# A change to a kernel

A Trainium2 kernel in Tile. Each change is traced through the code before it is run; then its result is given, and at the end why.

## The inputs

From the reference program:

~~~python
kernel_name = 'mk_gnn_preln_d4_gnn_r8_ff2d4a'
~~~

The reference program's inputs, by name, type and shape:

~~~text
x: float32 [6250, 128]
src: int32 [100000]
dst: int32 [100000]
edge_attr_32: float32 [100000, 32]
edge_attr_4: float32 [100000, 4]
edge_weight: float32 [100000]
edge_weight_n2: float32 [100000]
L0_gnn_ln_gamma: float32 [128]
L0_gnn_ln_beta: float32 [128]
L0_gnn_W_in: float32 [128, 128]
L0_gnn_b_in: float32 [128]
L0_gnn_W_u: float32 [128, 8]
L0_gnn_b_u: float32 [8]
L0_gnn_W_v: float32 [128, 8]
L0_gnn_W_ff: float32 [128, 128]
L0_gnn_b_ff: float32 [128]
L1_gnn_W: float32 [128, 128]
L1_gnn_b: float32 [128]
L1_gnn_gamma: float32 [128]
L1_gnn_beta: float32 [128]
L2_gnn_W1: float32 [128, 128]
L2_gnn_as1: float32 [128]
L2_gnn_ad1: float32 [128]
L2_gnn_b1: float32 [128]
L2_gnn_W2: float32 [128, 128]
L2_gnn_as2: float32 [128]
L2_gnn_ad2: float32 [128]
L2_gnn_b2: float32 [128]
L3_gnn_rad_W1: float32 [32, 128]
L3_gnn_rad_b1: float32 [128]
L3_gnn_rad_W2: float32 [128, 128]
L3_gnn_rad_b2: float32 [128]
L3_gnn_sph_W1: float32 [4, 128]
L3_gnn_sph_b1: float32 [128]
L3_gnn_sph_W2: float32 [128, 128]
L3_gnn_sph_b2: float32 [128]
L3_gnn_Wq: float32 [4, 32, 32]
L3_gnn_Wk: float32 [4, 32, 32]
L3_gnn_Wv: float32 [4, 32, 32]
~~~

## The kernel

This version passes the check below. Parts that the changes do not touch are left out, as marked.

~~~python
from contextlib import ExitStack
import concourse.bass as bass
import concourse.tile as tile
from concourse import mybir
from concourse._compat import with_exitstack
from concourse.masks import make_identity
F32 = mybir.dt.float32
BF16 = mybir.dt.bfloat16
F16 = mybir.dt.float16
I32 = mybir.dt.int32
U16 = mybir.dt.uint16
AF = mybir.ActivationFunctionType
# ... lines 13 to 15 left out
PSUM = bass.MemoryType.PSUM
DRAM = bass.MemoryType.DRAM
N, D, E = 6250, 128, 100000
BL, NB = 125, 50
EP, EC = 125, 800
T = 840
SP, CH = 120, 7
SC = CH * 128
SLOTS = T * 128
KL, KS = 60, 4
KE = 100
NH, HD = 8, 16
# ... lines 28 to 35 left out
def floor_(k, pool, y, shape, name):
# ... lines 37 to 43 left out
    nc.vector.tensor_scalar(up, up, 1.0, None, op0=ALU.is_ge)
    nc.vector.tensor_tensor(f, f, up, op=ALU.add)
    return f
def block_of(k, pool, ids, name):
    y = pool.tile([EP, EC], F32, name=name + "_y")
    k.nc.vector.tensor_scalar(y, ids, 0.5, 1.0 / BL, op0=ALU.add, op1=ALU.mult)
    return floor_(k, pool, y, [EP, EC], name)
def sorted_positions(k, pool, digit, bins, in_tiles, first, name):
# ... lines 52 to 54 left out
    count = pool.tile([EP, bins], F32, name=name + "_n")
    for b in range(bins):
        eq = pool.tile([EP, EC], BF16, name=name + "_eq", bufs=2)
        nc.vector.tensor_scalar(eq, d, float(b), None, op0=ALU.is_equal, op1=ALU.add,
                                accum_out=count[:, b:b + 1])
    base = pool.tile([EP, bins], F32, name=name + "_base")
    total = pool.tile([EP, bins], F32, name=name + "_tot")
    with tc.tile_pool(name=name + "_ps", bufs=1, space=PSUM) as ps:
        before = ps.tile([EP, bins], F32, name=name + "_pb")
        nc.tensor.matmul(before, lhsT=k.below[:EP, :EP], rhs=count, start=True, stop=True)
        nc.vector.tensor_copy(base, before)
        whole = ps.tile([EP, bins], F32, name=name + "_pt")
        nc.tensor.matmul(whole, lhsT=k.ones[:EP, :EP], rhs=count, start=True, stop=True)
# ... lines 68 to 73 left out
    nc.vector.tensor_tensor_scan(ends, k.ones[:EP, :bins], total, 0.0, op0=ALU.mult, op1=ALU.add)
    begins = pool.tile([EP, bins], F32, name=name + "_beg")
    nc.vector.tensor_tensor(begins, ends, total, op=ALU.subtract)
    nc.vector.tensor_scalar(begins, begins, 128.0 if in_tiles else 1.0, float(first) - 1.0,
                            op0=ALU.mult, op1=ALU.add)
    nc.vector.tensor_tensor(base, base, begins, op=ALU.add)
# ... lines 80 to 83 left out
    for b in range(bins):
        eq = pool.tile([EP, EC], BF16, name=name + "_eq", bufs=2)
        nc.vector.tensor_scalar(eq, d, float(b), None, op0=ALU.is_equal)
        run = pool.tile([EP, EC], F32, name=name + "_run", bufs=2)
        nc.vector.tensor_tensor_scan(run, eq, zero, base[:, b:b + 1], op0=ALU.add, op1=ALU.add)
# ... lines 89 to 100 left out
def scatter_pairs(k, where, pairs, table, name):
    nc, tc = k.nc, k.tc
    with tc.tile_pool(name=name, bufs=2) as p, tc.For_i(0, EC, KE) as i:
# ... lines 104 to 108 left out
def block_of_tiles(k, ends, name):
    nc, tc = k.nc, k.tc
    blk = k.keep.tile([128, T], F32, name=name + "_blk")
    row = k.keep.tile([1, T], I32, name=name + "_row")
    with tc.tile_pool(name=name, bufs=1) as p, tc.tile_pool(name=name + "_ps", bufs=1, space=PSUM) as ps:
        et = ps.tile([NB, EP], F32, name=name + "_et")
        nc.tensor.transpose(et, ends, k.ident[:EP, :EP])
# ... lines 116 to 122 stand in the diff
            nc.tensor.matmul(b, lhsT=k.ones[:NB, :], rhs=ge[:, c], start=True, stop=True)
            nc.vector.tensor_scalar(blk[:, c], b, float(NB - 1), None, op0=ALU.min)
        nc.vector.tensor_copy(row, blk[0:1, :])
    return blk, row
def to_scan(k, ps, tl, out, name):
    nc = k.nc
    for c0, c1 in ((0, 4), (4, CH)):
        p = ps.tile([SP, 4, 128], F32, name="toscan")
        for c in range(c0, c1):
            nc.tensor.transpose(p[:, c - c0, :], tl[:, c::CH], k.ident)
        nc.any.tensor_copy(out[:, c0 * 128:c1 * 128], p[:, :c1 - c0, :].rearrange("p a b -> p (a b)"))
def to_tiles(k, ps, sc, out, name):
    nc = k.nc
    view = out.rearrange("j (p c) -> j c p", c=CH)
    for c0, c1 in ((0, 4), (4, CH)):
        p = ps.tile([128, 4, SP], F32, name="totiles")
        for c in range(c0, c1):
            nc.tensor.transpose(p[:, c - c0, :], sc[:, c * 128:(c + 1) * 128], k.ident[:SP, :SP])
        nc.any.tensor_copy(view[:, c0:c1, :], p[:, :c1 - c0, :])
def sort_by_target(k, src, dst):
    nc, tc = k.nc, k.tc
    given = k.dram.tile([E, 2], F32, name="edges_given")
    table = k.dram.tile([SLOTS + 2, 2], F32, name="edges_by_target")
    with tc.tile_pool(name="st", bufs=1) as p:
# ... lines 147 to 152 left out
        with tc.tile_pool(name="st0", bufs=1) as q:
# ... lines 154 to 156 left out
            nc.scalar.dma_start(si, src.rearrange("(p c) -> p c", p=EP))
            ni = q.tile([EP, EC], I32, name="ni")
            nc.sync.dma_start(ni[0:EP - 1, :], dst[1:1 + (EP - 1) * EC].rearrange("(p c) -> p c", c=EC))
            nc.sync.dma_start(ni[EP - 1:EP, 0:EC - 1], dst[1 + (EP - 1) * EC:E].rearrange("(p c) -> p c", p=1))
            nc.sync.dma_start(ni[EP - 1:EP, EC - 1:EC], dst[E - 1:E].rearrange("(p c) -> p c", p=1))
# ... lines 162 to 167 left out
            nc.vector.tensor_tensor(fell, pairs[:, :, 0], nf, op=ALU.is_gt)
# ... lines 169 to 171 left out
            with tc.tile_pool(name="st0_ps", bufs=1, space=PSUM) as ps:
                all_falls = ps.tile([1, 1], F32, name="all_falls")
                nc.tensor.matmul(all_falls, lhsT=k.ones[:EP, 0:1], rhs=falls, start=True, stop=True)
                nc.vector.tensor_copy(unsorted, all_falls)
        some = nc.values_load(unsorted[0:1, 0:1], min_val=0, max_val=E)
        with tc.If(some > 0):
            with tc.tile_pool(name="s1", bufs=1) as q:
                b = block_of(k, q, pairs[:, :, 0], "s1b")
                place = q.tile([EP, EC], F32, name="s1place")
                nc.vector.scalar_tensor_tensor(place, b, -float(BL), pairs[:, :, 0], op0=ALU.mult, op1=ALU.add)
                where, _ = sorted_positions(k, q, place, BL, False, 0, "s1")
                scatter_pairs(k, where, pairs, given, "s1sc")
        with tc.tile_pool(name="s2", bufs=1) as q:
# ... lines 185 to 187 left out
            where, ends = sorted_positions(k, q, b, NB, True, 1, "s2")
            k.blk, k.blk_row = block_of_tiles(k, ends, "bt")
            scatter_pairs(k, where, pairs2, table, "s2sc")
    k.src_tl = k.keep.tile([128, T], I32, name="src_tl")
    k.loc_tl = k.keep.tile([128, T], F32, name="loc_tl")
    k.reset_f = k.keep.tile([SP, SC], F32, name="reset_f")
    k.reset_b = k.keep.tile([SP, SC], F32, name="reset_b")
    k.first = k.keep.tile([SP, SC], F32, name="first")
    k.row_reset = k.keep.tile([SP, 2], F32, name="row_reset")
    with tc.tile_pool(name="lay", bufs=1) as p, tc.tile_pool(name="lay_ps", bufs=2, space=PSUM) as ps:
# ... lines 198 to 200 left out
        nc.vector.tensor_tensor(k.first, prev[:, :, 0], here[:, :, 0], op=ALU.not_equal)
        nc.vector.tensor_scalar(k.reset_f, k.first, -BIG, None, op0=ALU.mult)
# ... lines 203 to 212 left out
def sort_by_source(k, src, dst, attr32, attr4, w1, w2):
    nc, tc = k.nc, k.tc
    k.pairs3 = table = k.dram.tile([SLOTS, PW], F32, name="edges_by_source")
    with tc.tile_pool(name="ss", bufs=1) as p:
# ... lines 217 to 222 left out
        with tc.tile_pool(name="ss0", bufs=1) as q:
# ... lines 224 to 238 left out
        a32 = attr32.rearrange("(p c) f -> p c f", p=EP)
        a4 = attr4.rearrange("(p c) f -> p c f", p=EP)
        with tc.tile_pool(name="s3sc", bufs=2) as q, tc.For_i(0, EC, KE) as i:
# ... lines 242 to 249 left out
def norm_transposed(k, pool, ps, b0, nb, gamma=None, beta=None):
# ... lines 251 to 305 left out
def add_to_blocks(k, ps, oh, rows, row, t0, acc, width):
    nc = k.nc
    flat = acc.rearrange("l b w -> l (b w)")
    for t in range(KS):
# ... lines 310 to 312 left out
        at = flat[:, bass.ds(b * width, width)]
        nc.vector.tensor_tensor(at, at, p, op=ALU.add)
# ... lines 315 to 325 left out
    row = pool.tile([1, KL], I32, name="row")
    nc.vector.tensor_copy(row, blk_row[:, bass.ds(i, KL)])
    return ix, loc, row
def edge_scores(k, u_table, nodes, heads, e_tl, top_tl=None):
    nc, tc = k.nc, k.tc
    width = nodes.shape[2]
    with tc.tile_pool(name="es", bufs=2) as p, tc.tile_pool(name="es_ps", bufs=2, space=PSUM) as ps:
        with tc.For_i(0, T, KL) as i:
            ix, loc, row = staged(k, p, i, k.src_tl, k.loc_tl, k.blk_row)
            for t0 in range(0, KL, KS):
# ... lines 336 to 341 left out
                to = e_tl[:, bass.ds(i + t0, KS), :]
# ... lines 343 to 352 left out
    both = pool.tile([SP, 2, heads], F32, name="ca_b")
# ... lines 354 to 358 left out
    rows = pool.tile([heads, 2, SP], F32, name="ca_r")
# ... lines 360 to 370 left out
def softmax_weights(k, e_tl, heads, top_tl=None, m_tl=None):
    nc, tc = k.nc, k.tc
    with tc.tile_pool(name="sw", bufs=1) as p, tc.tile_pool(name="sw_ps", bufs=1, space=PSUM) as ps:
# ... lines 374 to 402 left out
def messages(k, table, acc, ex_tl=None, heads=0, more=None, ones=False):
    nc, tc = k.nc, k.tc
    width = acc.shape[2]
    with tc.tile_pool(name="ms", bufs=2) as p, tc.tile_pool(name="ms_ps", bufs=2, space=PSUM) as ps:
        nc.vector.memset(acc, 0.0)
        with tc.For_i(0, T, KL) as i:
            ix, loc, row = staged(k, p, i, k.src_tl, k.loc_tl, k.blk_row)
            for t0 in range(0, KL, KS):
                rows = p.tile([128, KS, width], F32, name="ms_r", bufs=4)
                gather(k, rows[:, :, 0:D], table, ix, t0)
                at = D
# ... lines 414 to 439 left out
def layer0(k, gamma, beta, w_in, b_in, w_u, b_u, w_v, w_ff, b_ff):
# ... lines 441 to 443 left out
    with tc.tile_pool(name="l0", bufs=1) as c:
        v = c.tile([BL, NB, NH], F32, name="l0_v")
        acc = c.tile([BL, NB, D + NH + 1], F32, name="l0_acc")
# ... lines 447 to 449 left out
        with tc.tile_pool(name="l0n", bufs=2) as p, tc.tile_pool(name="l0w", bufs=1) as q, \
                tc.tile_pool(name="l0_ps", bufs=2, space=PSUM) as ps:
# ... lines 452 to 474 left out
        messages(k, xw, acc, ex, NH, ones=True)
        nc.vector.tensor_copy(k.deg, acc[:, :, D + NH])
        with tc.tile_pool(name="l0f", bufs=2) as p, tc.tile_pool(name="l0f_ps", bufs=2, space=PSUM) as ps:
# ... lines 478 to 480 left out
            for b0, nb in GROUPS:
# ... lines 482 to 486 left out
                aT = transposed(k, p, ps, a, nb)
# ... lines 488 to 491 left out
def layer1(k, w, bias, gamma, beta):
    nc, tc = k.nc, k.tc
    xw = k.dram.tile([N, D], F32, name="l1_xw")
    with tc.tile_pool(name="l1", bufs=1) as c:
        own = c.tile([BL, NB, D], F32, name="l1_own")
        acc = c.tile([BL, NB, D], F32, name="l1_acc")
# ... lines 498 to 500 left out
        with tc.tile_pool(name="l1n", bufs=2) as p, tc.tile_pool(name="l1_ps", bufs=2, space=PSUM) as ps:
# ... lines 502 to 509 left out
        with tc.tile_pool(name="l1f", bufs=2) as p, tc.tile_pool(name="l1f_ps", bufs=1, space=PSUM) as ps:
# ... lines 511 to 539 left out
def gat(k, name, w, a_s, a_d, bias, out, before=None):
# ... lines 541 to 543 left out
    with tc.tile_pool(name=name, bufs=1) as c:
        own = c.tile([BL, NB, D], F32, name=name + "_own")
        acc = c.tile([BL, NB, D + 2], F32, name=name + "_acc")
# ... lines 547 to 551 left out
        with tc.tile_pool(name=name + "n", bufs=2) as p, tc.tile_pool(name=name + "_ps", bufs=1, space=PSUM) as ps:
# ... lines 553 to 582 left out
        messages(k, table, acc, ex, 1, more=m)
        with tc.tile_pool(name=name + "f", bufs=2) as p:
# ... lines 585 to 604 left out
def layer3(k, rw1, rb1, rw2, rb2, sw1, sb1, sw2, sb2, wq, wk, wv, out):
    nc, tc = k.nc, k.tc
    kvs = k.dram.tile([N, 2 * D], F32, name="l3_kv")
    with tc.tile_pool(name="l3", bufs=1) as c:
        q = c.tile([BL, NB, D], F32, name="l3_q")
        acc = c.tile([BL, NB, D], F32, name="l3_acc")
        nc.vector.memset(acc, 0.0)
        r1 = c.tile([36, D], F32, name="l3_r1")
        nc.sync.dma_start(r1[0:32, :], rw1)
        nc.sync.dma_start(r1[32:36, :], sw1)
        r2, s2 = load_cols(k, c, rw2, "l3_r2"), load_cols(k, c, sw2, "l3_s2")
        b1, c1 = load_col(k, c, rb1, "l3_b1"), load_col(k, c, sb1, "l3_c1")
        b2, c2 = load_row(k, c, rb2, "l3_b2", 128), load_row(k, c, sb2, "l3_c2", 128)
        nc.vector.tensor_tensor(b2, b2, c2, op=ALU.add)
        with tc.tile_pool(name="l3n", bufs=2) as p, tc.tile_pool(name="l3_ps", bufs=2, space=PSUM) as ps:
            w = c.tile([D, 3, D], F32, name="l3_w")
            nc.vector.memset(w, 0.0)
            for n, a in enumerate((wq, wk, wv)):
                for h in range(H3):
                    s = slice(h * D3, (h + 1) * D3)
                    nc.sync.dma_start(w[s, n, s], a[h])
            for b0, nb in GROUPS:
                hT = norm_transposed(k, p, ps, b0, nb)
                y = blocks_matmul(k, ps, hT, w[:, 0, :], nb, D, "l3_y")
                nc.scalar.copy(q[:, b0:b0 + nb, :], y[:, :nb, :])
# ... lines 630 to 634 left out
        edges = k.pairs3.rearrange("(t j) f -> j t f", j=128)
        with tc.tile_pool(name="l3e", bufs=2) as p, tc.tile_pool(name="l3e_ps", bufs=1, space=PSUM) as ps:
            with tc.For_i(0, T, KL) as i:
# ... lines 638 to 641 left out
                for t0 in range(0, KL, KS):
                    ed = p.tile([128, KS, PW], F32, name="l3_ed", bufs=4)
                    nc.sync.dma_start(ed, edges[:, bass.ds(i + t0, KS), :])
# ... lines 645 to 647 left out
                    nc.vector.scalar_tensor_tensor(loc, blk[:, t0:t0 + KS], -float(BL), ed[:, :, 0], op0=ALU.mult, op1=ALU.add)
                    kv = p.tile([128, KS, 2 * D], F32, name="l3_kvs", bufs=4)
                    gather(k, kv, kvs, ix, 0)
                    at = ps.tile([36, KS, 128], F32, name="l3_at")
                    for t in range(KS):
                        nc.tensor.transpose(at[:, t, :], ed[:, t, 4:40], k.ident)
                    aT = p.tile([36, KS, 128], F32, name="l3_aT")
                    nc.scalar.copy(aT, at)
                    g = []
                    for rows, bias, n in ((slice(0, 32), b1, "l3_h1"), (slice(32, 36), c1, "l3_h2")):
                        h = ps.tile([D, KS, 128], F32, name=n)
                        nc.tensor.matmul(h, lhsT=r1[rows, :], rhs=aT[rows], start=True, stop=True)
                        s = p.tile([D, KS, 128], F32, name=n + "s")
                        nc.scalar.activation(s, h, AF.Silu, bias=bias)
# ... lines 662 to 680 left out
                    add_to_blocks(k, ps, oh, ms, row, t0, acc, D)
        for b0 in range(0, NB, 10):
            bs = slice(b0, b0 + 10)
            nc.vector.tensor_tensor(acc[:, bs, :], acc[:, bs, :], k.x[:, bs, :], op=ALU.add)
            nc.sync.dma_start(rows_of(out, b0, 10), acc[:, bs, :])
def constants(k):
    nc = k.nc
    k.ident = k.keep.tile([128, 128], F32, name="ident")
    make_identity(nc, k.ident)
    k.ones = k.keep.tile([128, 128], F32, name="ones")
    nc.vector.memset(k.ones, 1.0)
    k.eps = k.keep.tile([128, 1], F32, name="eps")
# ... lines 693 to 700 stand in the diff
    nc.vector.tensor_scalar(k.below, diff, 0.0, None, op0=ALU.is_gt)
    k.below_b = k.keep.tile([128, 128], BF16, name="below_b")
    nc.vector.tensor_copy(k.below_b, k.below)
    k.ones_b = k.keep.tile([128, 128], BF16, name="ones_b")
    nc.vector.tensor_copy(k.ones_b, k.ones)
NR = 49
NP = NR * 128
DUMMY = NP
JC = 48
# ... lines 710 to 715 left out
COL = [sum(CAPS[:b]) for b in range(NR + 1)]
TC = COL[NR]
TB = 18
TT = NR * TB
NGROUPS = [(b, min(4, NR - b)) for b in range(0, NR, 4)]
def survey(k, dst):
    nc, tc = k.nc, k.tc
    k.node_i = k.keep.tile([128, NR], I32, name="node_i")
    k.start_i = k.keep.tile([128, NR], I32, name="start_i")
    k.degree = k.keep.tile([128, NR], F32, name="degree")
    k.odd = k.keep.tile([1, 1], I32, name="odd")
    with tc.tile_pool(name="sv", bufs=1) as p:
        odd = p.tile([1, 2], F32, name="sv_odd")
        deg = p.tile([128, NR], F32, name="sv_deg")
        with tc.tile_pool(name="sv0", bufs=1) as q, tc.tile_pool(name="sv0_ps", bufs=1, space=PSUM) as ps:
# ... lines 731 to 734 left out
            nc.scalar.dma_start(ni[EP - 1:EP, 0:EC - 1], dst[1 + (EP - 1) * EC:E].rearrange("(p c) -> p c", p=1))
            nc.scalar.dma_start(ni[EP - 1:EP, EC - 1:EC], dst[E - 1:E].rearrange("(p c) -> p c", p=1))
# ... lines 737 to 744 left out
            KC = 16
            with tc.tile_pool(name="sv1", bufs=3) as r:
                for c0 in range(0, EC, KC):
                    a = r.tile([EP, KC, 128], BF16, name="sv_a")
                    nc.vector.tensor_tensor(a, k.iota_l[:EP, None, :].to_broadcast([EP, KC, 128]),
                                            lo[:, c0:c0 + KC, None].to_broadcast([EP, KC, 128]), op=ALU.is_equal)
                    b = r.tile([EP, KC, NR], BF16, name="sv_b")
                    nc.vector.tensor_tensor(b, k.iota_l[:EP, None, :NR].to_broadcast([EP, KC, NR]),
                                            hi[:, c0:c0 + KC, None].to_broadcast([EP, KC, NR]), op=ALU.is_equal)
                    for c in range(KC):
                        nc.tensor.matmul(hist, lhsT=a[:, c, :], rhs=b[:, c, :], start=(c0 + c == 0), stop=(c0 + c == EC - 1))
            fell = q.tile([EP, EC], F32, name="sv_fell")
            falls = q.tile([EP, 1], F32, name="sv_falls")
            nc.vector.tensor_tensor(fell, di, ni, op=ALU.is_gt)
            nc.vector.tensor_reduce(falls, fell, axis=AX.X, op=ALU.add)
            fall_ps = ps.tile([1, 1], F32, name="sv_fall_ps")
            nc.tensor.matmul(fall_ps, lhsT=k.ones[:EP, 0:1], rhs=falls, start=True, stop=True)
# ... lines 762 to 764 left out
        nc.gpsimd.iota(val[:, 0, :], pattern=[[128, NR]], base=0, channel_multiplier=1, allow_small_or_imprecise_dtypes=True)
        one_nr = k.ones[:, :NR]
# ... lines 767 to 769 left out
        with tc.tile_pool(name="sv2_ps", bufs=1, space=PSUM) as ps:
            st = ps.tile([128, NR], F32, name="sv_st")
            nc.tensor.matmul(st, lhsT=k.below, rhs=deg, start=True, stop=False)
            nc.tensor.matmul(st, lhsT=k.ones, rhs=upto, start=False, stop=True)
# ... lines 774 to 777 left out
        nc.vector.tensor_scalar(real, val[:, 0, :], float(N), None, op0=ALU.is_lt)
        nc.vector.scalar_tensor_tensor(key, deg, 1.0, real, op0=ALU.add, op1=ALU.mult)
        nc.vector.tensor_scalar(key, key, float(KEYS - 1), None, op0=ALU.min)
# ... lines 781 to 789 left out
        sums = p.tile([128, KEYS], F32, name="sv_sums")
# ... lines 791 to 795 left out
        with tc.tile_pool(name="sv3_ps", bufs=1, space=PSUM) as ps:
# ... lines 797 to 818 left out
        with tc.tile_pool(name="sv4", bufs=1) as q, tc.tile_pool(name="sv4_ps", bufs=1, space=PSUM) as ps:
# ... lines 820 to 838 left out
        over = p.tile([1, NR], F32, name="sv_over")
        nc.vector.tensor_tensor(over, k.degree[0:1, :], caps, op=ALU.is_gt)
        nc.vector.tensor_reduce(odd[:, 1:2], over, axis=AX.X, op=ALU.add)
        both = p.tile([1, 1], F32, name="sv_both")
        nc.vector.tensor_tensor(both, odd[:, 0:1], odd[:, 1:2], op=ALU.add)
        nc.vector.tensor_copy(k.odd, both)
def places(k, src):
# ... lines 846 to 848 left out
    with tc.tile_pool(name="pl", bufs=1) as p:
# ... lines 850 to 857 left out
        it = p.tile([128, JC], F32, name="pl_it")
        nc.gpsimd.iota(it, pattern=[[1, JC]], base=0, channel_multiplier=0, allow_small_or_imprecise_dtypes=True)
# ... lines 860 to 887 left out
def fetch(k, p, table, b, width, name, more=0):
# ... lines 889 to 894 left out
def normed(k, p, x, out):
# ... lines 896 to 901 left out
    nc.scalar.activation(r[:, 0:1], mv[:, 1:2], AF.Sqrt, bias=k.eps)
    nc.vector.reciprocal(r[:, 0:1], r[:, 0:1])
    nc.vector.scalar_tensor_tensor(r[:, 1:2], mv[:, 0:1], -1.0, r[:, 0:1], op0=ALU.mult, op1=ALU.mult)
    nc.scalar.activation(out, x, AF.Relu, bias=r[:, 1:2], scale=r[:, 0:1])
def times(k, p, ps, h, w, width):
    nc = k.nc
    ty = ps.tile([128, 512], F32, name="tm_ty")
    nc.tensor.transpose(ty[:, 0:128], h, k.ident)
    hT = p.tile([128, 128], F32, name="tm_hT")
    nc.scalar.copy(hT, ty[:, 0:128])
# ... lines 912 to 914 left out
def with_scores(k, c, ps, w, scores, name):
# ... lines 916 to 920 left out
    at = 0
    for s in scores:
        nc.sync.dma_start(a[:, at:at + s.shape[1]], s)
        at += s.shape[1]
    ty = ps.tile([128, 512], F32, name="tm_ty")
    nc.tensor.transpose(ty[:, 0:128], full[:, 0:D], k.ident)
# ... lines 927 to 932 left out
def fast0_nodes(k, c, x, gamma, beta, w_in, b_in, w_u, b_u, w_v, table, xv):
    nc, tc = k.nc, k.tc
    W = D + 2 * NH
    with tc.tile_pool(name="f0", bufs=2) as p, tc.tile_pool(name="f0_ps", bufs=2, space=PSUM) as ps:
        w, a = with_scores(k, c, ps, w_in, (w_u, w_v), "f0_w")
        g, bt = load_row(k, c, gamma, "f0_g", 128), load_row(k, c, beta, "f0_bt", 128)
        bias = c.tile([128, W], F32, name="f0_bias")
        nc.sync.dma_start(bias[:, 0:D], b_in.rearrange("(o f) -> o f", o=1).to_broadcast([128, D]))
        nc.vector.memset(bias[:, D:W], 0.0)
        nc.sync.dma_start(bias[:, D:D + NH], b_u.rearrange("(o f) -> o f", o=1).to_broadcast([128, NH]))
# ... lines 943 to 945 left out
        nc.vector.tensor_tensor(bias[:, D:W], bias[:, D:W], y[:, 0:2 * NH], op=ALU.add)
# ... lines 947 to 953 left out
        def norm(out, v, nb):
# ... lines 955 to 961 left out
            nc.scalar.activation(st[:, :nb, 3], st[:, :nb, 2], AF.Sqrt, bias=k.eps, scale=1.0 / D)
# ... lines 963 to 965 left out
        for b0, nb in NGROUPS:
# ... lines 967 to 973 left out
            ys = p.tile([128, 4, D + NH], F32, name="f0_ys")
            for b in range(nb):
                y = times(k, p, ps, h[:, b, :], w, W)
                nc.vector.tensor_tensor(ys[:, b, :], y[:, 0:D + NH], bias[:, 0:D + NH], op=ALU.add)
                nc.vector.tensor_tensor(nat[:, b0 + b, D:D + NH], y[:, D + NH:W], bias[:, D + NH:W], op=ALU.add)
# ... lines 979 to 994 stand in the diff
    nc.vector.tensor_tensor(b2, b2, c2, op=ALU.add)
    scale = c.tile([EP, EC], F32, name="ew_scale")
    lane = c.tile([EP, EC], F32, name="ew_lane")
    with tc.tile_pool(name="ew0", bufs=1) as q:
        w = q.tile([EP, EC], F32, name="ew_w")
        nc.sync.dma_start(scale, ew1.rearrange("(p c) -> p c", p=EP))
        nc.sync.dma_start(w, ew2.rearrange("(p c) -> p c", p=EP))
        nc.vector.scalar_tensor_tensor(scale, scale, float(D3) ** -0.5, w, op0=ALU.mult, op1=ALU.mult)
        i = q.tile([EP, EC], I32, name="ew_i")
        nc.scalar.dma_start(i, src.rearrange("(p c) -> p c", p=EP))
        j = q.tile([EP, EC], I32, name="ew_j")
# ... lines 1006 to 1031 stand in the diff
                y = ay[:EP, 256 + n * D:256 + (n + 1) * D]
# ... lines 1033 to 1043 stand in the diff
    b = q.tile([128, TC], I32, name="sp_b")
    nc.vector.tensor_scalar(b, k.ell, 7, None, op0=ALU.logical_shift_right)
    d = q.tile([128, TC], BF16, name="sp_d")
    nc.vector.tensor_copy(d, b)
    count = q.tile([128, NR], F32, name="sp_count")
    yield
    for n in range(NR):
        eq = q.tile([128, TC], BF16, name="sp_eq", bufs=2)
        nc.vector.tensor_scalar(eq, d, float(n), None, op0=ALU.is_equal, op1=ALU.add, accum_out=count[:, n:n + 1])
        yield
# ... lines 1054 to 1066 stand in the diff
    zero = q.tile([128, TC], BF16, name="sp_z")
    nc.vector.memset(zero, 0.0)
    pos = q.tile([128, TC], F32, name="sp_pos")
    nc.vector.memset(pos, -1.0)
    yield
    for n in range(NR):
        eq = q.tile([128, TC], BF16, name="sp_eq", bufs=2)
        nc.vector.tensor_scalar(eq, d, float(n), None, op0=ALU.is_equal)
        run = q.tile([128, TC], F32, name="sp_run", bufs=2)
        nc.vector.tensor_tensor_scan(run, eq, zero, base[:, n:n + 1], op0=ALU.add, op1=ALU.add)
        nc.vector.copy_predicated(pos, eq.bitcast(U16), run)
        yield
    w, x = q.tile([128, TC], I32, name="sp_w"), q.tile([128, TC], I32, name="sp_x")
    nc.vector.tensor_copy(w, pos)
    nc.vector.tensor_scalar(x, w, 7, None, op0=ALU.logical_shift_right)
    nc.vector.tensor_copy(k.tile3, x)
# ... lines 1083 to 1098 stand in the diff
        nc.vector.tensor_scalar(t, it, k.tile3[:, cc:cc + 1], None, op0=ALU.is_equal)
        l = c.tile([128, 2, 128], F16, name="sr_l", bufs=2)
        lane = k.lane3[:, cc:cc + 1]
        nc.vector.tensor_scalar(l[:, 0, :], it[:, 0:128], lane, float(cc + 1), op0=ALU.is_equal, op1=ALU.mult)
        nc.vector.tensor_scalar(l[:, 1, :], it[:, 0:128], lane, own, op0=ALU.is_equal, op1=ALU.mult)
        for n in range(2):
            for h in range(2):
                nc.tensor.matmul(acc[:, n, h, 0:HT], lhsT=l[:, n, :], rhs=t[:, h * HT:(h + 1) * HT],
                                 start=(cc == 0), stop=(cc == TC - 1))
        yield
    for h in range(2):
        lo = c.tile([128, HT], F32, name="sr_lo")
        nc.scalar.copy(lo, acc[:, 1, h, 0:HT])
        nc.vector.scalar_tensor_tensor(k.ids[:, h * HT:(h + 1) * HT], acc[:, 0, h, 0:HT], 128.0, lo, op0=ALU.mult, op1=ALU.add)
    yield
def take(steps, n):
    for _ in range(n):
        if next(steps, 0) == 0:
            return
def fast_layers(k, x, src, edges, l0, l1, l2a, l2b, l3, after):
    nc, tc = k.nc, k.tc
    gamma, beta, w_in, b_in, w_u, b_u, w_v, w_ff, b_ff = l0
    with ExitStack() as ctx:
        c = k.fast = ctx.enter_context(tc.tile_pool(name="fast", bufs=1))
# ... lines 1123 to 1127 left out
        with tc.tile_pool(name="f0c", bufs=1) as q:
            fast0_nodes(k, q, x, gamma, beta, w_in, b_in, w_u, b_u, w_v, t0, xv)
        places(k, src)
# ... lines 1131 to 1135 left out
        b1, g1, e1 = (load_row(k, c, a, n, 128) for a, n in zip(l1[1:], ("b1", "g1", "e1")))
        b2, b3 = load_row(k, c, l2a[3], "b2", 128), load_row(k, c, l2b[3], "b3", 128)
        with tc.tile_pool(name="fw_ps", bufs=1, space=PSUM) as ps:
# ... lines 1139 to 1142 left out
        for n, a in enumerate(l3[8:11]):
            for h in range(H3):
                s = slice(h * D3, (h + 1) * D3)
                nc.sync.dma_start(w4[s, n, s], a[h])
        k.pairs = k.dram.tile([(TC + 1) * 128, 2 * D + 1], F32, name="pair_rows")
        none = c.tile([128, 2 * D + 1], F32, name="pair_none")
        nc.gpsimd.memset(none, 0.0)
        nc.gpsimd.memset(none[:, D:D + 1], -1.0)
        nc.scalar.dma_start(k.pairs[0:128, :], none)
        dinv = c.tile([128, NR], F32, name="dinv")
# ... lines 1153 to 1164 stand in the diff
                    in_offset=bass.IndirectOffsetOnAxis(ap=k.node_i[:, b:b + 1], axis=0))
                n = CAPS[b]
                rows = fetch(k, p, t0, b, D + NH, "g0_x")
                e = p.tile([128, WM, NH], F32, name="g0_e")[:, :n, :]
                nc.vector.tensor_tensor(e, rows[:, :n, D:D + NH], xp[:, b, None, D:D + NH].to_broadcast([128, n, NH]), op=ALU.add)
# ... lines 1170 to 1186 left out
                h = p.tile([128, D], F32, name="g0_h")
                normed(k, p, xb, h)
                y = times(k, p, ps, h, w1, D)
                nc.vector.tensor_scalar(own[:, b, 0:D], y, dinv[:, b:b + 1], None, op0=ALU.mult)
                by_node(k, t1, own[:, b, 0:D], b, "t1")
# ... lines 1192 to 1200 stand in the diff
                return min(128, N - b * 128)
            with tc.tile_pool(name="g1_st", bufs=1, space=PSUM) as ps1:
                mean = ps1.tile([128, D], F32, name="g1_mean")
                for b in range(NR):
                    n = CAPS[b]
                    rows = fetch(k, p, t1, b, D, "g1_x")
                    a = acc[:, b, :]
                    nc.vector.tensor_reduce(a, rows[:, :n, :].rearrange("p w d -> p d w"), axis=AX.X, op=ALU.add)
                    nc.vector.tensor_tensor(a, a, own[:, b, 0:D], op=ALU.add)
                    nc.vector.scalar_tensor_tensor(a, a, dinv[:, b:b + 1], b1, op0=ALU.mult, op1=ALU.add)
                    nc.tensor.matmul(mean, lhsT=k.ones[:real(b), :], rhs=acc[:real(b), b, :], start=(b == 0), stop=(b == NR - 1))
                    take(weights, 3)
                    take(ids, 6)
# ... lines 1214 to 1216 left out
            with tc.tile_pool(name="g1_st2", bufs=1, space=PSUM) as ps1:
                var = ps1.tile([128, D], F32, name="g1_var")
                for b0, nb in NGROUPS:
                    a = acc[:, b0:b0 + nb, :]
# ... lines 1221 to 1223 left out
                    for b in range(b0, b0 + nb):
                        nc.tensor.matmul(var, lhsT=k.ones[:real(b), :], rhs=sq[:real(b), b - b0, :], start=(b == 0), stop=(b == NR - 1))
                nc.scalar.activation(r, var, AF.Sqrt, bias=k.eps, scale=1.0 / N)
            nc.vector.reciprocal(r, r)
            nc.vector.tensor_tensor(r, r, g1, op=ALU.mult)
            with tc.tile_pool(name="g1_ps", bufs=2, space=PSUM) as ps:
                for b0, nb in NGROUPS:
                    a = acc[:, b0:b0 + nb, :]
# ... lines 1232 to 1241 left out
        for name, table, bias in (("g2", t2, b2), ("g3", t3, b3)):
            with tc.tile_pool(name=name, bufs=2) as p, tc.tile_pool(name=name + "_ps", bufs=2, space=PSUM) as ps:
                for b in range(NR):
                    n = CAPS[b] + 1
                    rows = fetch(k, p, table, b, D + 1, name + "_x", more=1)
                    nc.scalar.copy(rows[:, n - 1, :], own[:, b, 0:D + 1])
# ... lines 1248 to 1252 left out
                    nc.scalar.activation(e, e, AF.Exp, bias=s[:, 0:1])
# ... lines 1254 to 1259 left out
                    nc.vector.scalar_tensor_tensor(a, a, s[:, 2:3], bias, op0=ALU.mult, op1=ALU.add)
                    if name == "g2":
# ... lines 1262 to 1264 left out
                        nc.vector.tensor_copy(own[:, b, :], y)
                        by_node(k, t3, own[:, b, 0:D + 1], b, "t3")
                        take(weights, 3)
                    else:
                        pair_rows(k, p, ps, xp[:, b, 0:D], a, w4, b, after)
# ... lines 1270 to 1275 stand in the diff
    n = CAPS[b]
    qx = p.tile([128, 2 * D], F32, name="pr_qx")
    nc.vector.tensor_tensor(qx[:, D:2 * D], x, a, op=ALU.add)
    h = p.tile([128, D], F32, name="pr_h")
    normed(k, p, qx[:, D:2 * D], h)
    y = times(k, p, ps, h, w, 3 * D)
    nc.scalar.copy(qx[:, 0:D], y[:, 0:D])
    by_node(k, after, qx, b, "after")
    kv = p.tile([128, 2, D], F32, name="pr_kv")
    nc.scalar.copy(kv, y[:, D:3 * D].rearrange("p (a d) -> p a d", a=2))
    for c0 in range(0, n, WE):
        m = min(WE, n - c0)
        at = k.start_i[:, b:b + 1]
        if c0:
            at = p.tile([128, 1], I32, name="pr_at")
            nc.vector.tensor_scalar(at, k.start_i[:, b:b + 1], c0, None, op0=ALU.add)
        e = p.tile([128, WE, D + 1], F32, name="pr_e")
        nc.gpsimd.indirect_dma_start(
            out=e[:, 0:m, :].rearrange("p w d -> p (w d)"), out_offset=None, in_=k.edges,
            in_offset=bass.IndirectOffsetOnAxis(ap=at, axis=0))
        nc.vector.tensor_tensor(e[:, 0:m, 0:D], e[:, 0:m, 0:D], kv[:, 0:1, :].to_broadcast([128, m, D]), op=ALU.mult)
        first = (COL[b] + c0 + 1) * 128
        to = k.pairs[first:first + m * 128, :].rearrange("(w p) f -> p w f", p=128)
        nc.sync.dma_start(to[:, :, 0:D + 1], e[:, 0:m, :])
        nc.scalar.dma_start(to[:, :, D + 1:2 * D + 1], kv[:, 1:2, :].to_broadcast([128, m, D]))
def fast_pairs(k, after, out):
    nc, tc = k.nc, k.tc
    with tc.tile_pool(name="fp", bufs=2) as p, tc.tile_pool(name="fp_ps", bufs=2, space=PSUM) as ps:
        for h in range(NR):
            qx = p.tile([128, 2 * D], F32, name="fp_qx")
            nc.sync.dma_start(qx, after[h * 128:(h + 1) * 128, :])
            rows = p.tile([128, TB, 2 * D + 1], F32, name="fp_rows", bufs=3)
            for t in range(TB):
                nc.gpsimd.indirect_dma_start(
                    out=rows[:, t, :], out_offset=None, in_=k.pairs,
                    in_offset=bass.IndirectOffsetOnAxis(ap=k.ids[:, h * TB + t:h * TB + t + 1], axis=0))
            oh = p.tile([128, TB, 128], F32, name="fp_oh")
            nc.vector.tensor_tensor(oh, k.iota_l[:, None, :].to_broadcast([128, TB, 128]),
                                    rows[:, :, D:D + 1].to_broadcast([128, TB, 128]), op=ALU.is_equal)
            al = p.tile([128, TB, H3], F32, name="fp_al")
            for t0 in range(0, TB, 4):
                nt = min(4, TB - t0)
                ts = slice(t0, t0 + nt)
                tr = ps.tile([128, 4, 128], F32, name="fp_tr")
                for t in range(nt):
                    nc.tensor.transpose(tr[:, t, :], oh[:, t0 + t, :], k.ident)
                ot = p.tile([128, 4, 128], F32, name="fp_ot")
                nc.scalar.copy(ot[:, :nt, :], tr[:, :nt, :])
# ... lines 1324 to 1331 left out
            acc = ps.tile([128, D], F32, name="fp_acc")
            for t in range(TB):
                nc.tensor.matmul(acc, lhsT=oh[:, t, :], rhs=rows[:, t, D + 1:2 * D + 1], start=(t == 0), stop=(t == TB - 1))
            y = p.tile([128, D], F32, name="fp_y")
            nc.vector.tensor_tensor(y, qx[:, D:2 * D], acc, op=ALU.add)
# ... lines 1337 to 1339 left out
def tile_gnn(ctx: ExitStack, tc: tile.TileContext, x, src, dst, attr32, attr4, ew1, ew2, l0, l1, l2a, l2b, l3, out):
# ... lines 1341 to 1343 left out
    k.keep = ctx.enter_context(tc.tile_pool(name="keep", bufs=1))
    k.dram = ctx.enter_context(tc.tile_pool(name="dram", bufs=1, space=DRAM))
    constants(k)
    survey(k, dst)
    after = k.dram.tile([NP, 2 * D], F32, name="after")
    k.ids = k.keep.tile([128, TT], I32, name="ids")
    k.odd3 = k.keep.tile([1, 1], I32, name="odd3")
    odd = nc.values_load(k.odd[0:1, 0:1], min_val=0, max_val=E + NR)
    with tc.If(odd > 0) as cmp:
        keep = k.keep
        with tc.tile_pool(name="any", bufs=1) as k.keep:
# ... lines 1355 to 1360 left out
            with tc.tile_pool(name="l2", bufs=1) as p:
# ... lines 1362 to 1365 left out
        k.keep = keep
# ... lines 1367 to 1370 left out
    with tc.If(odd3 > 0) as cmp:
        keep = k.keep
        with tc.tile_pool(name="late", bufs=1) as k.keep:
# ... lines 1374 to 1377 left out
        k.keep = keep
    with cmp.Else():
        fast_pairs(k, after, out)
_EDGES = ['x', 'src', 'dst', 'edge_attr_32', 'edge_attr_4', 'edge_weight', 'edge_weight_n2']
# ... lines 1382 to 1390 left out
def kernel(**inputs):
# ... lines 1392 to 1402 left out
    edges = [given(n) for n in _EDGES]
# ... lines 1404 to 1413 left out
~~~

## The check

Each version is built for the chip and then run in the instruction-level simulator with its race detector on. The run must end, and the outputs must be finite and agree with the reference within bounds. A version can fail by a data race, a semaphore race, a deadlock, NaN or inf, wrong values, a read of memory that it has not written, or a refusal by the build. The simulator fills memory that was never written with NaN and refuses most reads of bytes that still belong to an earlier tile. Tile gives a tile its slot at its first write; tiles of one tag take their slots in the order in which the code first writes them, while other ready work may be reordered; a deadlock over slots is found when the kernel is built.

## Change 1, to the kernel above

~~~diff
--- before.py
+++ after.py
@@ -116,7 +116,7 @@
         e = p.tile([NB, 1], F32, name=name + "_e")
         nc.vector.tensor_copy(e, et[:, 0:1])
         ge = p.tile([NB, T], F32, name=name + "_ge")
-        nc.vector.tensor_scalar(ge, k.iota_t[:NB, :], e, None, op0=ALU.is_ge)
+        nc.vector.tensor_scalar(ge, k.iota_t[:NB, :T], e, None, op0=ALU.is_ge)
         for h in range(2):
             c = slice(h * (T // 2), (h + 1) * (T // 2))
             b = ps.tile([128, T // 2], F32, name=name + "_b")
@@ -693,8 +693,8 @@
     nc.vector.memset(k.eps, EPS)
     k.iota_l = k.keep.tile([128, 128], F32, name="iota_l")
     nc.gpsimd.iota(k.iota_l, pattern=[[1, 128]], base=0, channel_multiplier=0, allow_small_or_imprecise_dtypes=True)
-    k.iota_t = k.keep.tile([128, T], F32, name="iota_t")
-    nc.gpsimd.iota(k.iota_t, pattern=[[1, T]], base=0, channel_multiplier=0, allow_small_or_imprecise_dtypes=True)
+    k.iota_t = k.keep.tile([128, TT], F32, name="iota_t")
+    nc.gpsimd.iota(k.iota_t, pattern=[[1, TT]], base=0, channel_multiplier=0, allow_small_or_imprecise_dtypes=True)
     diff = k.keep.tile([128, 128], F32, name="diff")
     nc.gpsimd.iota(diff, pattern=[[1, 128]], base=0, channel_multiplier=-1, allow_small_or_imprecise_dtypes=True)
     k.below = k.keep.tile([128, 128], F32, name="below")
@@ -979,16 +979,24 @@
             rows = slice(b0 * 128, (b0 + nb) * 128)
             nc.sync.dma_start(table[rows, :].rearrange("(b l) f -> l b f", l=128), ys[:, :nb, :])
             nc.sync.dma_start(xv[rows, :].rearrange("(b l) f -> l b f", l=128), nat[:, b0:b0 + nb, :])
+def by_engines(start, out, in_):
+    for rows in (slice(0, 112), slice(112, EP)):
+        start(out[rows], in_[rows])
 def edge_weights(k, c, ps, src, attr32, attr4, ew1, ew2, rw1, rb1, rw2, rb2, sw1, sb1, sw2, sb2):
     nc, tc = k.nc, k.tc
-    KC = 10
+    KC, KO = 20, 10
     k.edges = k.dram.tile([E + RUN, D + 1], F32, name="edge_rows")
     z = c.tile([RUN, D + 1], F32, name="ew_z")
     nc.gpsimd.memset(z, 0.0)
     nc.scalar.dma_start(k.edges[E:E + RUN, :], z)
-    r1 = c.tile([36, D], F32, name="ew_r1")
-    nc.sync.dma_start(r1[0:32, :], rw1)
-    nc.sync.dma_start(r1[32:36, :], sw1)
+    r1 = c.tile([128, D], F32, name="ew_r1")
+    s1 = c.tile([96, 8, D], F32, name="ew_s1")
+    nc.gpsimd.memset(s1, 0.0)
+    for g in range(4):
+        nc.sync.dma_start(r1[32 * g:32 * (g + 1), :], rw1)
+    for g in range(3):
+        for v in range(8):
+            nc.sync.dma_start(s1[32 * g + 4 * v:32 * g + 4 * (v + 1), v, :], sw1)
     r2, s2 = load_cols(k, c, rw2, "ew_r2"), load_cols(k, c, sw2, "ew_s2")
     b1, c1 = load_col(k, c, rb1, "ew_b1"), load_col(k, c, sb1, "ew_c1")
     b2, c2 = load_row(k, c, rb2, "ew_b2", 1), load_row(k, c, sb2, "ew_c2", 1)
@@ -1006,26 +1014,37 @@
         nc.vector.tensor_scalar(j, i, 127, None, op0=ALU.bitwise_and)
         nc.vector.tensor_copy(lane, j)
     yield
-    a32 = attr32.rearrange("(p c) f -> p c f", p=EP)
-    a4 = attr4.rearrange("(p c) f -> p c f", p=EP)
-    to = k.edges[0:E, :].rearrange("(p c) f -> p c f", p=EP)
+    a32 = attr32.rearrange("(p c) f -> p (c f)", p=EP)
+    a4 = attr4.rearrange("(p c) f -> p (c f)", p=EP)
+    to = k.edges[0:E, :].rearrange("(p c) f -> p (c f)", p=EP)
     for c0 in range(0, EC, KC):
-        cs = slice(c0, c0 + KC)
-        a = c.tile([EP, KC, 36], F32, name="ew_a", bufs=2)
-        nc.sync.dma_start(a[:, :, 0:32], a32[:, cs, :])
-        nc.sync.dma_start(a[:, :, 32:36], a4[:, cs, :])
-        out = c.tile([EP, KC, D + 1], F32, name="ew_out", bufs=2)
-        nc.vector.tensor_copy(out[:, :, D], lane[:, cs])
+        a = c.tile([EP, KC * 32], F32, name="ew_a", bufs=2)
+        by_engines(nc.sync.dma_start, a, a32[:, c0 * 32:(c0 + KC) * 32])
+        d = c.tile([EP, KC * 4], F32, name="ew_d", bufs=2)
+        by_engines(nc.sync.dma_start, d, a4[:, c0 * 4:(c0 + KC) * 4])
+        dT = c.tile([KC * 4, EP], F32, name="ew_dT", bufs=2)
+        aT = out = None
         for t in range(0, KC, 2):
             ay = ps.tile([128, 512], F32, name="ew_ay")
-            for n in range(2):
-                nc.tensor.transpose(ay[:36, n * EP:(n + 1) * EP], a[:, t + n, :], k.ident[:EP, :EP])
-            aT = c.tile([36, 2 * EP], F32, name="ew_aT", bufs=2)
-            nc.scalar.copy(aT, ay[:36, 0:2 * EP])
+            if t == 0:
+                nc.tensor.transpose(ay[:KC * 4, 0:EP], d, k.ident[:EP, :EP])
+                nc.scalar.copy(dT, ay[:KC * 4, 0:EP])
+            if t % 4 == 0:
+                nc.tensor.transpose(ay[:, EP:2 * EP], a[:, t * 32:(t + 4) * 32], k.ident[:EP, :EP])
+                aT = c.tile([128, EP], F32, name="ew_aT", bufs=2)
+                nc.scalar.copy(aT, ay[:, EP:2 * EP])
+            if t % KO == 0:
+                out = c.tile([EP, KO, D + 1], F32, name="ew_out", bufs=2)
+                nc.vector.tensor_copy(out[:, :, D], lane[:, c0 + t:c0 + t + KO])
             h = ps.tile([D, 2, 2 * EP], F32, name="ew_h")
             g = c.tile([D, 2, 2 * EP], F32, name="ew_g", bufs=2)
-            for n, (rows, bias) in enumerate(((slice(0, 32), b1), (slice(32, 36), c1))):
-                nc.tensor.matmul(h[:, n, :], lhsT=r1[rows, :], rhs=aT[rows], start=True, stop=True)
+            for n in range(2):
+                e = slice(n * EP, (n + 1) * EP)
+                at = (t + n) % 4 * 32
+                nc.tensor.matmul(h[:, 0, e], lhsT=r1[at:at + 32, :], rhs=aT[at:at + 32, :], start=True, stop=True)
+                at, v = (t + n) // 8 * 32, (t + n) % 8
+                nc.tensor.matmul(h[:, 1, e], lhsT=s1[at:min(at + 32, KC * 4), v, :], rhs=dT[at:min(at + 32, KC * 4), :], start=True, stop=True)
+            for n, bias in enumerate((b1, c1)):
                 nc.scalar.activation(g[:, n, :], h[:, n, :], AF.Silu, bias=bias)
             for n in range(2):
                 e = slice(n * EP, (n + 1) * EP)
@@ -1033,11 +1052,12 @@
                 nc.tensor.matmul(y, lhsT=g[:, 0, e], rhs=r2, start=True, stop=False)
                 nc.tensor.matmul(y, lhsT=g[:, 1, e], rhs=s2, start=False, stop=False)
                 nc.tensor.matmul(y, lhsT=k.ones[0:1, :EP], rhs=b2, start=False, stop=True)
-                nc.scalar.activation(out[:, t + n, 0:D], y, AF.Identity, scale=scale[:, c0 + t + n:c0 + t + n + 1])
-            if t + 2 == KC:
-                nc.sync.dma_start(to[:, cs, :], out)
+                nc.scalar.activation(out[:, t % KO + n, 0:D], y, AF.Identity, scale=scale[:, c0 + t + n:c0 + t + n + 1])
+            if (t + 2) % KO == 0:
+                at = (c0 + t + 2 - KO) * (D + 1)
+                by_engines(nc.sync.dma_start, to[:, at:at + KO * (D + 1)], out.rearrange("p c f -> p (c f)"))
             yield
-def source_places(k, c, q):
+def source_places(k, c, q, acc):
     nc, tc = k.nc, k.tc
     k.tile3 = c.tile([128, TC], F32, name="sp_tile")
     k.lane3 = c.tile([128, TC], F32, name="sp_lane")
@@ -1054,13 +1074,12 @@
     base = q.tile([128, NR], F32, name="sp_base")
     first = q.tile([128, NR], F32, name="sp_first")
     nc.gpsimd.iota(first, pattern=[[TB * 128, NR]], base=-1, channel_multiplier=0, allow_small_or_imprecise_dtypes=True)
-    with tc.tile_pool(name="sp_ps", bufs=1, space=PSUM) as ps:
-        y = ps.tile([128, 2, NR], F32, name="sp_y")
-        nc.tensor.matmul(y[:, 0, :], lhsT=k.below, rhs=count, start=True, stop=True)
-        nc.vector.tensor_tensor(base, y[:, 0, :], first, op=ALU.add)
-        nc.tensor.matmul(y[:, 1, :], lhsT=k.ones, rhs=count, start=True, stop=True)
-        over = q.tile([1, NR], F32, name="sp_over")
-        nc.vector.tensor_scalar(over, y[0:1, 1, :], float(TB * 128), None, op0=ALU.is_gt)
+    y = acc[:, 0, :, 0:NR]
+    nc.tensor.matmul(y[:, 0, :], lhsT=k.below, rhs=count, start=True, stop=True)
+    nc.vector.tensor_tensor(base, y[:, 0, :], first, op=ALU.add)
+    nc.tensor.matmul(y[:, 1, :], lhsT=k.ones, rhs=count, start=True, stop=True)
+    over = q.tile([1, NR], F32, name="sp_over")
+    nc.vector.tensor_scalar(over, y[0:1, 1, :], float(TB * 128), None, op0=ALU.is_gt)
     odd = q.tile([1, 1], F32, name="sp_odd")
     nc.vector.tensor_reduce(odd, over, axis=AX.X, op=ALU.add)
     nc.vector.tensor_copy(k.odd3, odd)
@@ -1083,16 +1102,13 @@
     nc.vector.tensor_scalar(x, w, 127, None, op0=ALU.bitwise_and)
     nc.vector.tensor_copy(k.lane3, x)
     yield
-def source_rows(k, c, ps):
+def source_rows(k, c, acc):
     nc = k.nc
     HT = TT // 2
     it = c.tile([128, TT], F16, name="sr_it")
-    f = c.tile([128, TT], F32, name="sr_f")
-    nc.gpsimd.iota(f, pattern=[[1, TT]], base=0, channel_multiplier=0, allow_small_or_imprecise_dtypes=True)
-    nc.scalar.copy(it, f)
+    nc.scalar.copy(it, k.iota_t)
     own = c.tile([128, 1], F32, name="sr_own")
     nc.gpsimd.iota(own, pattern=[[0, 1]], base=0, channel_multiplier=1, allow_small_or_imprecise_dtypes=True)
-    acc = ps.tile([128, 2, 2, 512], F32, name="sr_acc")
     yield
     for cc in range(TC):
         t = c.tile([128, TT], F16, name="sr_t", bufs=2)
@@ -1153,12 +1169,14 @@
         nc.scalar.activation(dinv, k.degree, AF.Sqrt, bias=k.ones[:, 0:1])
         nc.vector.reciprocal(dinv, dinv)
         later = ctx.enter_context(tc.tile_pool(name="later", bufs=1))
-        weights = edge_weights(k, later, ctx.enter_context(tc.tile_pool(name="later_ps", bufs=1, space=PSUM)),
-                               src, *edges, *l3[0:8])
+        places3 = ctx.enter_context(tc.tile_pool(name="sr_ps", bufs=1, space=PSUM)).tile([128, 2, 2, 512], F32, name="sr_acc")
+        mlp = ctx.enter_context(ExitStack())
+        weights = edge_weights(k, mlp.enter_context(tc.tile_pool(name="mlp", bufs=1)),
+                               mlp.enter_context(tc.tile_pool(name="mlp_ps", bufs=1, space=PSUM)), src, *edges, *l3[0:8])
         take(weights, 1)
         with tc.tile_pool(name="g0s", bufs=1) as ps0, \
                 tc.tile_pool(name="g0", bufs=2) as p, tc.tile_pool(name="g0_ps", bufs=2, space=PSUM) as ps:
-            spots = source_places(k, later, ps0)
+            spots = source_places(k, later, ps0, places3)
             for b in range(NR):
                 nc.gpsimd.indirect_dma_start(
                     out=xp[:, b, :], out_offset=None, in_=xv,
@@ -1192,9 +1210,7 @@
                 take(spots, 3)
                 take(weights, 3)
             take(spots, 3 * NR)
-        rows_ps = ctx.enter_context(tc.tile_pool(name="sr_ps", bufs=1, space=PSUM))
-        ids = source_rows(k, later, rows_ps)
-        take(ids, 1)
+        ids = source_rows(k, later, places3)
         with tc.tile_pool(name="g1", bufs=2) as p:
             acc = p.tile([128, NR, D], F32, name="acc", bufs=1)
             def real(b):
@@ -1270,6 +1286,8 @@
                     take(ids, 6)
                 if name == "g2":
                     take(weights, EC)
+            if name == "g2":
+                mlp.close()
         take(ids, TC)
 def pair_rows(k, p, ps, x, a, w, b, after):
     nc = k.nc
~~~

### Trace

1. Hunks in order.
- `block_of_tiles`: reads `k.iota_t[:NB, :T]`.
- `constants`: `iota_t` grows from T = 840 to TT = 49·18 = 882 columns.
- `by_engines` splits a DMA into rows 0:112 and 112:125. KC = 20, KO = 10. `r1` becomes [128, D] with four copies of `rw1`. New `s1` [96, 8, D] is zeroed, then gets 24 DMAs of `sw1`.
- Edge loop: flat `a`, `d`; new `dT`; `aT` [128, EP]; transposes into `ay`; four matmuls into PSUM tile `h`; `out` holds KO columns.
- Output index `t % KO + n`; store every KO columns; `source_places` takes `acc`.
- Pool `sp_ps` goes; `y = acc[:, 0, :, 0:NR]`.
- `source_rows` copies `k.iota_t` and takes `acc` from outside.
- `sr_ps` opens earlier as `places3`; pools `mlp` and `mlp_ps` replace `later`/`later_ps` for the edge weights.
- `take(ids, 1)` is dropped.
- `mlp.close()` follows g2.

2. `iota_t`. `ge` is [50, 840] and the slice `[:NB, :T]` matches it. `it` is [128, 882] and the copy matches; values up to 881 are exact in fp16. Other readers of `iota_t`, if any, are in lines left out.

3. Weights. `r1[32g:32g+32]` for g = 0..3 covers all 128 partitions. `s1` is written at rows 32g+4v to 32g+4v+4, plane v; the last is g = 2, v = 7, rows 92:96, in bounds. All other bytes come from `memset(s1, 0.0)`, which Tile orders before the DMAs into the same tile.

4. Transposes. At t = 0, `d` [125, 80] goes to `ay[:80, 0:125]`, so `dT` row 4c+f is feature f of column c. At t = 0, 4, ..., 16, `a[:, 32t:32t+128]` goes to `ay[:, 125:250]`; the last slice is 512:640 = KC·32. The copies read exactly those regions. `y` lies at columns 256:512 of the same bank, and each `y` group opens with `start=True` after the transposes in TensorE program order, with no other start inside the group. Is `aT` still right at t = 2? It holds columns 0..3 in SBUF from t = 0, and `at` = 64, 96 picks columns 2, 3. That closes.

5. Index of the second branch. Column 0: at = 0, v = 0, rows 0:32, nonzero weights in rows 0:4. Column 9: at = 32, v = 1, nonzero rows 36:40 = 4·9. Column 19: at = 64, v = 3, slice 64:80, nonzero rows 76:80 = 4·19. All `dT` rows read (0:80) were written. The arithmetic equals the old `sw1` product.

6. PSUM size of `h`. [128, 2, 250] fp32 is 2000 bytes a partition: one bank. All four matmuls of a step write it, at columns 0, 250, 125, 375, on all four quadrants. Each has `start=True, stop=True`; clearing bits leaves data intact, so nothing accumulates wrongly.

7. Row tiles of those four matmuls, from the operands' start partitions:
- t = 0: 0, 0, 32, 0.
- t = 2: 64, 0, 96, 0.
- t = 10: 64, 32, 96, 32.
- t = 16: 0 (K = 32), 64 (K = 16), 32, 64.
- t = 18: 64, 64, 96, 64.
The Trainium skill, TensorE: Matmul & The Clock Gate, states that the row position follows the start partition of `lhsT`/`rhs`, that 0/32/64/96 are the legal ones, and that K = 32 matmuls in distinct row groups run concurrently, starting and ending in program order. So operand placement is legal, and neighbours from different row tiles overlap in time.

8. Does anything separate them? The Trainium skill, PSUM — Partial Sum Buffer, states that different row tiles may not access one bank at the same time, that software must synchronise them, and that two TensorE writes from different row tiles of one tiling mode into one bank × quadrant raise the collision error. Tile gives two TensorE instructions queue order only, which does not cover different row tiles. In the new code the activations moved into their own loop, `for n, bias in enumerate((b1, c1))`, after all four matmuls, and the regions of `h` are disjoint, so no data dependency links the matmuls.

9. The passing code also wrote `h[:, 0]` from rows 0:32 and `h[:, 1]` from rows 32:36. There the sequence was matmul, `activation(g[:, n], h[:, n])`, matmul. Tile serialises a same-bank pair of two engines within a tensor, so ScalarE waited for the first matmul to complete and the second matmul waited for ScalarE. Those two waits go with the hunk. First trip now: matmul 2 (rows 0:32 of `s1`, waits for `dT`), matmul 3 (rows 32:64 of `r1` and `aT`). The inputs of matmul 3 are `r1` and `aT`; a wait on them orders it after DMAs and a ScalarE copy, not after matmul 2. Two row tiles write one bank on the same partitions with no completion edge: a PSUM bank conflict at c0 = 0, t = 0, on every schedule.

10. Store. t = 8: at = c0·129, ten columns 0..9; t = 18: at = (c0+10)·129. Last trip: c0 = 780, end at 800·129, the row length. `out[:, :, D]` and ten activations fill each tile before the store. Yields: 1 + 40·10 = 401, equal to the former 1 + 80·5.

11. `places3`. It is [128, 2, 2, 512], four banks; `y[:, 0]` is bank 0 and `y[:, 1]` bank 1, both written with start before they are read. `source_rows` opens every bank with `start=(cc == 0)`, after the earlier VectorE reads of the same tile. Dropping `take(ids, 1)` delays the generator by one step; `take(ids, TC)` at the end allows TC more, on top of the 49·6 asked for in each of g1, g2 and g3.

12. PSUM budget in g0: `sr_ps` 4 banks, `mlp_ps` 2 (`ew_ay`, `ew_h`), `g0_ps` with `tm_ty` at bufs = 2 makes 8. Whether lines 912 to 914 and 1170 to 1186 add a tag is left out. The passing code held the same 4 + 2 banks through `g1_ps` and g2, whose pools call `times` too, so `times` fits in two banks. Formerly `sp_ps` needed one bank in g0, which bounds `g0_ps` by 5, that is 4 at bufs = 2; the printed lines show 2.

13. SBUF. `a` is 2·2560, `d` 2·320, `dT` and `aT` 2·500 each, `s1` 4096 bytes; `sr_f` (3528) goes. Growth is small; the total cannot be formed.

14. `mlp.close()` sits after the `with` of g2, when `take(weights, EC)` has drained the generator. Pools opened after `mlp` (g0, g1, g2) have closed, and `sr_ps` opened before it, so nesting holds. The first store into `k.edges` precedes the reads in `pair_rows` during g3.

15. Weighing. Values, shapes and first writes check out. A PSUM overflow in g0 would come first but rests on unseen lines. The fault the printed lines show is steps 8 and 9: consecutive matmuls from different row tiles into the one bank of `h`, with the ScalarE waits that separated them removed. It sits on the `fast_layers` path, whose selection depends on the drawn inputs. The forecast is a PSUM bank conflict reported as a race in the first edge-weight step.

Verdict before the run: it fails with a data race (chance of passing: 30 in 100).

### Result

The version failed with a data race.

~~~text
PsumBankConflict: PSUM bank conflict (core 0): PE WRITE(ew_h_15485) and the earlier PE WRITE(ew_h_15485) both use PSUM bank 5, partitions 0-31, and nothing orders them: the earlier instruction is PE instruction #1782 and engine PE is only synchronized with PE instructions through #1780. PSUM collision: two Tensor Engine matmuls from different row tiles (stationary operands at SBUF partitions 0 and 32, tiling mode 32x128) write the same PSUM bank quadrant (partitions 0-127 and 0-127) without ordering. The PE array runs different row tiles of one tiling mode concurrently; on trn2 this is NRT error 1004 (PSUM_COLLISION) at 4 or more fp32 columns per matmul and silently wrong sums at 1-2 columns.
Prior Instruction I-15488 :  PE Matmult wait:S[Pool_49]>=38 out=[dt.float32@ew_h_15485_set+250:[[500, 128], [1, 125]]] in=[dt.float32@ew_dT_15476_set:[[125, 32], [1, 125]], dt.float32@ew_s1_15217_set:[[1024, 32], [1, 128]]] start_tensor_calc=True stop_tensor_calc=True tile_size=(32, 128) tile_position=(0, 0) 
Current Instruction I-15489 :  PE Matmult wait:S[DMAHW0_49]>=192 out=[dt.float32@ew_h_15485_set+125:[[500, 128], [1, 125]]] in=[dt.float32@ew_aT_15481_set+4000:[[125, 32], [1, 125]], dt.float32@ew_r1_15216_set+4096:[[128, 32], [1, 128]]] start_tensor_calc=True stop_tensor_calc=True tile_size=(32, 128) tile_position=(32, 0) 
~~~

## Trying a fix

Steps 8 and 9 found it: I-15488 is the `s1` matmul (row tile 0, offset 250), I-15489 the next `r1` matmul (row tile 32, offset 125), both in bank 5 of `ew_h`. PE is synchronized only through #1780, short of #1782. Here a ScalarE read can separate the matmuls of differing row tiles.

~~~diff
--- before.py
+++ after.py
@@ -1043,8 +1043,10 @@
                 at = (t + n) % 4 * 32
                 nc.tensor.matmul(h[:, 0, e], lhsT=r1[at:at + 32, :], rhs=aT[at:at + 32, :], start=True, stop=True)
+                nc.scalar.activation(g[:, 0, e], h[:, 0, e], AF.Silu, bias=b1)
+            for n in range(2):
+                e = slice(n * EP, (n + 1) * EP)
                 at, v = (t + n) // 8 * 32, (t + n) % 8
                 nc.tensor.matmul(h[:, 1, e], lhsT=s1[at:min(at + 32, KC * 4), v, :], rhs=dT[at:min(at + 32, KC * 4), :], start=True, stop=True)
-            for n, bias in enumerate((b1, c1)):
-                nc.scalar.activation(g[:, n, :], h[:, n, :], AF.Silu, bias=bias)
+            nc.scalar.activation(g[:, 1, :], h[:, 1, :], AF.Silu, bias=c1)
             for n in range(2):
                 e = slice(n * EP, (n + 1) * EP)
~~~

Each `r1` matmul is now read by ScalarE before the next write of the bank, and the two `s1` matmuls share a row tile because `t` is even. The last activation guards the following step's slot. No tile or bank is added; each step has one more activation. Regions and values stay the same. The main risk is a later fault that the early stop at c0 = 0, t = 0 hid, such as in `places3` or `mlp.close()`. Chance of passing: 85 in 100.

The patched version passed the check.

The run bears out that a ScalarE read between the matmuls orders writes from different row tiles, and that the outputs agree; the patched version was not run on a chip. The patch cures the fault. The ScalarE read is one way to order the writes, not the only one that the rule allows: `h` could also be split so that matmuls of different row tiles write separate PSUM tiles, if banks are free. The patch gives up the overlap of differing row tiles and splits the `r1` activation in two; the flat loads, the row slices and `dT` stay. Where both row tiles are 32, as at t = 8, the row-tile rule alone does not call for the wait before the first `s1` matmul.

## Why change 1 failed

The rule is in the Trainium skill, PSUM — Partial Sum Buffer: different row tiles must not write one bank at once, and software must synchronise them. Before the change, the activation on `h` stood between the two matmuls, and Tile's serialising of two engines on one bank ordered them.

A chip would be harmed (not run): at 125 columns, message and skill page both give error 1004.

The trace in hindsight. The forecast was right, by the right cause. Step 9 decided it and named the reported pair. Steps 6 to 8 supplied the single bank, the row positions and the rule.

Step 12 rested on left-out lines. The version built and ran, so the doubt about PSUM overflow in g0 is settled, as is step 13's SBUF total. The doubt in step 15 is settled too: the inputs take the `fast_layers` path. Step 9's account of what protected the old code is borne out by the patched version, which passes with ScalarE reads back between the matmuls.

To carry over. When a change slices matmul operands at different start partitions (0, 32, 64, 96), or moves an evacuation out from between matmuls, list each matmul's row tile, output bank and the 32-partition quadrants it writes. Any two matmuls from different row tiles of one tiling mode that write one bank on a shared quadrant, neighbours or not, need a cure, such as separate banks or quadrants, a common row tile, or a completion wait or an explicit drain between them.
